# A change to a kernel

A Trainium2 kernel in raw Bass. Each change is traced through the code before it is run; then its result is given, and at the end why.

## The inputs

The reference program's inputs, by name, type and shape:

~~~text
dense_ctx: float32 [2048, 16]
ids: int32 [2048, 40]
tbl_0: float32 [125000, 64]
tbl_1: float32 [1000, 64]
tbl_2: float32 [12500, 64]
tbl_3: float32 [1000, 64]
tbl_4: float32 [125000, 64]
tbl_5: float32 [1250, 64]
tbl_6: float32 [125000, 64]
tbl_7: float32 [1250, 64]
tbl_8: float32 [1000, 64]
tbl_9: float32 [1000, 64]
tbl_10: float32 [1000, 64]
tbl_11: float32 [1000, 64]
tbl_12: float32 [1000, 64]
tbl_13: float32 [1000, 64]
tbl_14: float32 [1000, 64]
tbl_15: float32 [1250, 64]
tbl_16: float32 [1250, 64]
tbl_17: float32 [12500, 64]
tbl_18: float32 [1000, 64]
tbl_19: float32 [1000, 64]
tbl_20: float32 [1250, 64]
tbl_21: float32 [1000, 64]
tbl_22: float32 [1000, 64]
tbl_23: float32 [1250, 64]
tbl_24: float32 [12500, 64]
tbl_25: float32 [12500, 64]
tbl_26: float32 [12500, 64]
tbl_27: float32 [1250, 64]
tbl_28: float32 [1000, 64]
tbl_29: float32 [1000, 64]
tbl_30: float32 [12500, 64]
tbl_31: float32 [1250, 64]
tbl_32: float32 [12500, 64]
tbl_33: float32 [1250, 64]
tbl_34: float32 [1250, 64]
tbl_35: float32 [1250, 64]
tbl_36: float32 [1250, 64]
tbl_37: float32 [1250, 64]
tbl_38: float32 [1250, 64]
tbl_39: float32 [1250, 64]
W_top1: float32 [796, 512]
b_top1: float32 [512]
W_top2: float32 [512, 256]
b_top2: float32 [256]
W_top3: float32 [256, 1]
L0_rec_W: float32 [780, 64, 64]
~~~

## The kernel

This version passes the check below. Parts that the changes do not touch are left out, as marked.

~~~python
import concourse.bass as bass
from concourse import mybir
from contextlib import ExitStack
import itertools
BATCH, FIELDS, DIM = 2048, 40, 64
PAIRS = FIELDS * (FIELDS - 1) // 2
DENSE, H1, H2 = 16, 512, 256
P = 128
CB = 512
CHUNKS = BATCH // CB
SUB = CB // P
T = FIELDS // 2
FT = 4
FF = 2 * FT
ROW_REST = 4
ROW_RING = 3
REDUCE_LAG = 3
VECTOR_RING = 2
VECTOR_EVERY = 5
VECTOR_SPACE = 8
POOL_RING = 2
POOL_EVERY = 5
LEVELS = (32, 16, 8, 4, 2, 1)
TILE = 32
TILES = P // TILE
SUMB = 2
PRING = 6
LAG = 4
UBUF = 3
GRING = 4
SLOT = 4
WRING = 7
PIECE_RING = 3
HUB = FT
SWAP = T
EARLY = 9
EARLY_EVERY = 2
ZTWO = 2
EMB_RING = 14
TSTEPS = T // 2
M1, M2 = H1 // P, H2 // P
TOP_GROUPS = M1 + M2 + 1
TOP_EVERY = 6
TRANSPOSE_LEAD = 2
LANDING = 9
FIELD_STEPS = 4.2
FIRST_PART = 48
SECOND_CHUNK = 130
def pair(i, j):
    return i * FIELDS - i * (i + 1) // 2 + (j - i - 1)
def field(t, half):
    return 2 * HUB + 1 - half if t == SWAP else 2 * t + half
def make_columns():
# ... lines 54 to 68 left out
def banks_of(step):
    return (step[1], step[1] + 1) if step[0] == "half" else (HUB, HUB) if step[0] == "hub" else (step[2], step[2])
def moving(step, h, e):
    if step[0] == "half":
        return step[1] + h if h != e else step[2 + h]
    return step[1 + 2 * h + e] if step[0] == "hub" else step[1]
def fields_of(step, h, e):
    return field(moving(step, h, e), h), field(banks_of(step)[h], e)
RUNS = {0: (((6, 0, 5), (4, 5, 6), (6, 6, 8)), ((7, 0, 6), (5, 6, 8))),
        1: (((4, 0, 4), (2, 4, 5), (0, 5, 6), (2, 6, 8)), ((5, 0, 4), (3, 4, 6), (1, 6, 8)))}
AGAINST = {0: range(FF), 1: [f % FT for f in range(FF)]}
ROW_TILES = list(range(FT, T)) + [0, 1]
def runs_of(t):
    return RUNS[t] if t in RUNS else tuple(((2 * t + h, 0, FF),) for h in (0, 1))
def row_pairs(t):
    out, seen = [], set()
    for runs in runs_of(t):
        for at, first, last in runs:
            for f in AGAINST.get(t, range(FF))[first:last]:
                new = f != at and (at, f) not in seen and (f, at) not in seen and (t not in RUNS or f < at or f == at + 1)
                seen.add((at, f))
                out.append((at, f) if new else None)
    return out
def tiles_used(step):
    if step[0] == "two":
        return tiles_used(step[1]) + tiles_used(step[2])
    if step[0] == "row":
        return sorted({at // 2 for runs in runs_of(step[1]) for at, _, _ in runs})
    tiles = {*banks_of(step), *(moving(step, h, e) for h in (0, 1) for e in (0, 1))}
    return sorted({HUB if t == SWAP else t for t in tiles})
COLUMN_STEPS = make_columns()
ROW_STEPS = [("row", t, s) for t in [1, 0] + ROW_TILES[:-2] for s in range(SUB)]
N_COLUMNS = len(COLUMN_STEPS)
PARTS = 2
def make_whole():
    steps, rows = [], list(ROW_STEPS)
    every = (N_COLUMNS - ROW_REST) / len(rows)
    for m, step in enumerate(COLUMN_STEPS):
        while rows and m >= (len(ROW_STEPS) - len(rows)) * every:
            assert max(tiles_used(rows[0])) <= max(max(tiles_used(x)) for x in COLUMN_STEPS[:m + 1])
            steps.append(rows.pop(0))
        steps.append(step)
    assert not rows
    return steps
def make_first():
# ... lines 114 to 116 left out
        rows = [("row", x[1], q * SUB // PARTS + x[2] // PARTS) for x in ROW_STEPS if x[2] % PARTS == 0]
# ... lines 118 to 125 left out
    return steps
def spread(columns, rows):
    every = (len(columns) + 1) / (len(rows) + 1)
    out = []
    for m in range(len(columns) + 1):
        count = len(rows) if m == len(columns) else min(len(rows), int((m + 1) / every))
        out += rows[sum(x[0] == "row" for x in out):count]
        out += columns[m:m + 1]
    return out
WHOLE = make_whole()
FIRST = make_first()
N = len(WHOLE)
assert len(FIRST) == N
STEPS = [FIRST] + [WHOLE] * (CHUNKS - 1)
COLUMNS = [[n for n, s in enumerate(steps) if s[0] != "row"] for steps in STEPS]
ROWS = [[n for n, s in enumerate(steps) if s[0] == "row"] for steps in STEPS]
assert all(len(x) == N_COLUMNS // (PARTS if c == 0 else 1) * (PARTS if c == 0 else 1) for c, x in enumerate(COLUMNS))
GROUPS = 2
LAST_GROUP = GROUPS - 1
ROW_BLOCK = 2 * GROUPS
ROW_BLOCKS = -(-len(ROW_TILES) * 2 * FF // P)
ZG = ROW_BLOCK + ROW_BLOCKS
LAST_BLOCK = ZG - 1
DENSE_ROW = len(ROW_TILES) * 2 * FF - (ROW_BLOCKS - 1) * P
LASTK = DENSE_ROW + DENSE
assert LASTK <= P
H2_BLOCK = 2
def parts(c):
    return range(PARTS) if c == 0 else range(1)
def samples(c, q):
    width = CB // len(parts(c))
    return slice(q * width, (q + 1) * width)
def blocks_of(c, q):
    count = SUB // len(parts(c))
    return range(q * count, (q + 1) * count)
def part_of(c, n):
    return n * len(parts(c)) // N
def stream(c, q):
    return q if c == 0 else PARTS - 1 + c
STREAMS = stream(CHUNKS - 1, 0) + 1
WSLOTS = N_COLUMNS // SLOT
assert WSLOTS * SLOT == N_COLUMNS
def column_of(c, n):
    return len(parts(c)) * COLUMNS[c].index(n) % N_COLUMNS
def slot_of(c, n):
    return stream(c, part_of(c, n)) * WSLOTS + column_of(c, n) // SLOT
def make_pieces():
    out = []
    for c in range(CHUNKS):
        for n in ROWS[c]:
            x = stream(c, part_of(c, n)), STEPS[c][n][1]
            if x not in out:
                out.append(x)
    return out
PIECES = make_pieces()
PIECE = {x: i for i, x in enumerate(PIECES)}
def piece_of(c, n):
    return PIECE[stream(c, part_of(c, n)), STEPS[c][n][1]]
SLOT_DONE = {slot_of(c, n): c * N + n for c in range(CHUNKS) for n in COLUMNS[c]}
PIECE_DONE = {piece_of(c, n): c * N + n for c in range(CHUNKS) for n in ROWS[c]}
def make_loads():
    out = [(SLOT_DONE.get(x - WRING, -1), 2 * x / WRING, "slot", x) for x in range(STREAMS * WSLOTS)]
    out += [(PIECE_DONE.get(x - PIECE_RING, -1), 2 * x / PIECE_RING - 1, "piece", x) for x in range(len(PIECES))]
    return [x[2:] for x in sorted(out)]
LOADS = make_loads()
Z_FIRST = (0, P // 2)
assert Z_FIRST[1] % (SUMB * PARTS) == 0
def group_at(m):
    return max(g for g in range(GROUPS) if Z_FIRST[g] <= m)
def make_places():
    out, count = [], [0] * GROUPS
    for m, step in enumerate(COLUMN_STEPS):
        g = group_at(m)
        sums = []
        for halves in (((0, 0), (0, 1)), ((1, 0), (1, 1))):
            k = count[g]
            count[g] += 1
            sums += [(h, e, e, k % TILES, k // TILES) for h, e in halves]
        out.append(sums)
    assert max(count) <= P
    return out
PLACES = make_places()
Z_LAST = {}
for m, sums in enumerate(PLACES):
    for h, e, bank, cg, r in sums:
        Z_LAST[group_at(m), bank, cg] = m, h, e
def make_batches():
    out = []
    for c in range(CHUNKS):
        width = len(parts(c))
        batches = []
        for q in parts(c):
            for g in range(GROUPS):
                end = Z_FIRST[g + 1] if g < LAST_GROUP else N_COLUMNS
                for m in range(Z_FIRST[g], end, SUMB * width):
                    batches.append((q, g, range(m, min(m + SUMB * width, end))))
        out.append(batches)
    return out
BATCHES = make_batches()
SUMS_BEFORE = [sum(len(BATCHES[x]) for x in range(c)) for c in range(CHUNKS)]
def last_product(c, j):
    q, _, columns = BATCHES[c][j]
    return (q * N_COLUMNS + columns[-1]) // len(parts(c))
PRODUCT_SUMMED = {}
# ... lines 230 to 233 left out
Z_GROUPS = {}
for c in range(CHUNKS):
    for j, (q, g, _) in enumerate(BATCHES[c]):
        Z_GROUPS[c, g, q] = j
Z_ORDER = list(Z_GROUPS)
TOPS = [(1, m, ZG) for m in range(M1)] + [(2, m, M1) for m in range(M2)] + [(3, 0, M2)]
assert len(TOPS) == TOP_GROUPS
def make_needs():
    needs = {}
    for c in range(CHUNKS):
        for n, s in enumerate(STEPS[c]):
            for t in tiles_used(s):
                needs.setdefault((c, part_of(c, n), t // 2), n)
    return needs
NEEDS = make_needs()
def make_emb_last():
    out = {}
    for c in range(CHUNKS):
        for n, step in enumerate(STEPS[c]):
            for t in tiles_used(step):
                out[c, t // 2] = c * N + n
    return out
EMB_LAST = make_emb_last()
def emb_at(c, t):
    return (c * TSTEPS + t // 2) % EMB_RING * 2 + t % 2
def emb_before(c, i):
    x = c * TSTEPS + i - EMB_RING
    return EMB_LAST[divmod(x, TSTEPS)] if x >= 0 else None
def last_batch_step(c, j):
    return c * N + COLUMNS[c][last_product(c, j)] + LAG
def make_top_steps():
    out = []
    for c in range(1, CHUNKS):
        batches = [j for j in range(len(BATCHES[c])) if j % TOP_EVERY == 0]
        out += [last_batch_step(c, j) for j in batches[:TOP_GROUPS]]
    return out
TOP_STEPS = make_top_steps()
def make_reducers():
    rows = [c * N + n for c in range(CHUNKS) for n in ROWS[c]]
    early = [x for x in rows if x < N // PARTS and max(tiles_used(FIRST[x])) <= EARLY]
    on_vector = set(early[EARLY_EVERY - 1::EARLY_EVERY])
    on_vector.update([x for x in rows if x < N and x not in early][VECTOR_EVERY - 1::VECTOR_EVERY])
    for at in TOP_STEPS:
        on_vector.update([x for x in rows if x <= at and x // N == at // N][-VECTOR_RING:])
    others = [x for x in rows if x >= N and x not in on_vector]
    on_pool = set(others[POOL_EVERY - 1::POOL_EVERY])
    return [x for x in rows if x not in on_vector and x not in on_pool], sorted(on_vector), sorted(on_pool)
ON_SCALAR, ON_VECTOR, ON_POOL = make_reducers()
def reduced_in(c, which):
    return sum(x < (c + 1) * N for x in which)
def issue_step(c, q, f):
    if c == 0 and q == 0:
        return 0
    i, j = f // 4, f % 4
    here = NEEDS[c, q, i]
    before = NEEDS[c, q, i - 1] if i else here - 4
    in_time = c * N + before + j * (here - before) / 4 - 14
    steady = SECOND_CHUNK + FIELD_STEPS * ((c - 1) * FIELDS + f) if c else FIRST_PART + FIELD_STEPS / PARTS * f
    return max(1, int(min(in_time, steady)))
TRANSPOSES = [(c, i, q) for c in range(CHUNKS) for q in parts(c) for i in range(TSTEPS)]
TURN_OF = {x: n for n, x in enumerate(TRANSPOSES)}
# ... lines 295 to 308 left out
GATHERS, RING_USE, GATHERED = make_gathers()
RING_ORDER = list(RING_USE)
def make_order():
# ... lines 312 to 324 left out
    sums = [(c, j) for c in range(CHUNKS) for j in range(len(BATCHES[c]))]
    tops = []
    reduces, turns = [], []
    def add_sum():
        at, j = sums.pop(0)
        out.append(("sum", at, j))
        q, g, _ = BATCHES[at][j]
        if Z_GROUPS[at, g, q] == j:
            out.append(("copy z", at, g, q))
        return at, j
    for c in range(CHUNKS):
        for n in range(N):
# ... lines 337 to 344 left out
            while reduces and reduces[0][0] <= c * N + n:
                _, at, r = reduces.pop(0)
                out.append(("reduce", at, r))
                if c * N + n >= at * N + ROWS[at][-1] and not any(x[1] == at for x in reduces):
                    turns += [(c * N + n + LAG, at, x) for x in (0, 1)]
            while turns and turns[0][0] <= c * N + n:
                out.append(("turn",) + turns.pop(0)[1:])
            while sums and sums[0][0] * N + COLUMNS[sums[0][0]][last_product(*sums[0])] + LAG <= c * N + n:
                at, j = add_sum()
                if j == len(BATCHES[at]) - 1:
                    tops = [("top", at, group) for group in range(TOP_GROUPS)]
                elif tops and j % TOP_EVERY == 0:
                    out.append(tops.pop(0))
    out += [("reduce", at, r) for _, at, r in reduces]
    while sums:
# ... lines 360 to 365 left out
ORDER = make_order()
def make_pool_order():
    out = [(issue_step(c, q, 2 * t + e), "gather", c, q, t, e) for c, q, t in GATHERS for e in (0, 1)]
    for x in ON_POOL:
        place = max([i for i, o in enumerate(out) if o[0] <= x + 1], default=-1) + 1
        out.insert(place, (x + 1, "reduce", x))
    return [o[1:] for o in out]
POOL_ORDER = make_pool_order()
USES = [o for o in ORDER if o[0] in ("pairs", "transpose", "turn", "top")]
BUFFER = {o: i % UBUF for i, o in enumerate(USES)}
BEFORE = {o: USES[i - UBUF] if i >= UBUF else None for i, o in enumerate(USES)}
Z_COPIES = [o[1:] if o[0] == "copy z" else (o[1], ROW_BLOCK + 2 * o[2], 0) for o in ORDER if o[0] in ("copy z", "turn")]
Z_COPY = {x: i + 1 for i, x in enumerate(Z_COPIES)}
def pair_tower(nc, ids, tables, w_pairs, w_rows, dense, w1, b1, w2, b2, w3, y):
    f32 = mybir.dt.float32
    i32, u32 = mybir.dt.int32, mybir.dt.uint32
    ALU = mybir.AluOpType
    ACT = mybir.ActivationFunctionType
    ctx = ExitStack()
    with ctx:
        def sb(name, shape, dt=f32):
            return ctx.enter_context(nc.sbuf_tensor(name, shape, dt))
        def sem(name):
            return ctx.enter_context(nc.semaphore(name))
# ... lines 390 to 397 left out
        row_prod = sb("row_prod", [P, ROW_RING, 2, FF * DIM])
        row_prod_p = sb("row_prod_p", [P, POOL_RING, 2, FF * DIM])
        row_prod_v = sb("row_prod_v", [P, VECTOR_RING, 2, FF * DIM])
        row_sums = sb("row_sums", [P, 2, SUB, ROW_BLOCKS * P])
        z = sb("z", [P, ZG + ZTWO, CB])
        h1 = sb("h1", [P, M1, CB])
        h2 = z[:, H2_BLOCK:H2_BLOCK + M2, :]
        ysb = h1[0:1, 0, :]
        w12s = sb("w12s", [P, 2, ZG, P])
        w3s = sb("w3s", [P, M2])
        b1s = sb("b1s", [P, M1])
        b2s = sb("b2s", [P, M2])
        ident = sb("ident", [P, P])
        band = sb("band", [P, 2 * TILE - 1])
        u = ctx.enter_context(nc.psum_tensor("u", [P, UBUF, 2, CB], f32))
        zacc = ctx.enter_context(nc.psum_tensor("zacc", [P, 2, CB], f32))
        index_loaded = sem("index_loaded")
        rest_loaded = sem("rest_loaded")
        small_loaded = sem("small_loaded")
        w12_loaded = [sem(f"w12_loaded{i}") for i in (0, 1)]
        dense_loaded = sem("dense_loaded")
        ident_made = sem("ident_made")
        band_made = sem("band_made")
        sums_cleared = sem("sums_cleared")
# ... lines 422 to 435 left out
        z_copied = sem("z_copied")
        top_ready = sem("top_ready")
        top_copied = sem("top_copied")
        out_stored = sem("out_stored")
        block = ctx.enter_context(nc.Block())
        def z_blocks(c, q, count=1):
            first = q + (ZG * (c % 2) if q < ZTWO else 0)
            return z[:, first:first + count, :]
        @block.sync
        def _(sp):
            first = len(blocks_of(0, 0)) * FIELDS
            sp.dma_start(index[:, 0:first], ids[:, 0:first]).then_inc(index_loaded, 16)
            for i, (kind, x) in enumerate(LOADS):
                if i == WRING + PIECE_RING:
                    sp.dma_start(index[:, first:], ids[:, first:]).then_inc(rest_loaded, 16)
                if kind == "slot":
                    if x >= WRING:
                        sp.wait_ge(u_ready, SLOT_DONE[x - WRING] + 1)
                    sp.dma_start(weights[:, x % WRING, :, :], w_pairs[x % WSLOTS, :, :, :]).then_inc(w_loaded[x % WRING], 16)
                else:
                    if x >= PIECE_RING:
                        sp.wait_ge(u_ready, PIECE_DONE[x - PIECE_RING] + 1)
                    sp.dma_start(row_weights[:, x % PIECE_RING, :], w_rows[ROW_TILES.index(PIECES[x][1]), :, :]
                                 ).then_inc(piece_loaded[x % PIECE_RING], 16)
        @block.gpsimd
        def _(pool):
            pool.memset(ident[:, :], 0.0).then_inc(ident_made, 1)
            pool.wait_ge(ident_made, 1)
            pool.affine_select(out=ident[:, :], in_=ident[:, :], compare_op=ALU.not_equal, fill=1.0, base=0,
                               pattern=[[-1, P]], channel_multiplier=1).then_inc(ident_made, 1)
            pool.wait_ge(index_loaded, 16)
            def gather(c, q, t, e):
                if (c, q, t, e) == (0, 1, 0, 0):
                    pool.wait_ge(rest_loaded, 16)
                if e == 0 and t < FT:
                    if c >= 2 and t == 0:
                        pool.wait_ge(prod_ready, (c - 2) * N + ROWS[c - 2][-1] + 1)
                    if c >= 2:
                        pool.wait_ge(rows_transposed, TURN_OF[c - 2, t // 2, len(parts(c - 2)) - 1] + 1)
                elif e == 0 and RING_USE[c, q, t] >= GRING:
                    at, part, tile = RING_ORDER[RING_USE[c, q, t] - GRING]
                    pool.wait_ge(rows_transposed, TURN_OF[at, tile // 2, part] + 1)
                if issue_step(c, q, 2 * t + e):
                    pool.wait_ge(prod_ready, issue_step(c, q, 2 * t + e))
                for s in blocks_of(c, q):
                    col = (c * SUB + s) * FIELDS + 2 * t + e
                    if t < FT:
                        to = first_fields[:, c % 2, s, t * P + e * DIM:t * P + (e + 1) * DIM]
                        done = first_gathered[t]
                    else:
                        to = gathered[:, RING_USE[c, q, t] % GRING, s, e * DIM:(e + 1) * DIM]
                        done = rows_gathered[RING_USE[c, q, t] % GRING]
                    pool.indirect_dma_start(
                        out=to, out_offset=None, in_=tables[2 * t + e],
                        in_offset=bass.IndirectOffsetOnAxis(ap=index[:, col:col + 1].bitcast(u32), axis=0),
                    ).then_inc(done, 16)
            def reduce_row(at):
                c, n = divmod(at, N)
                r = ON_POOL.index(at)
                pool.wait_ge(prod_ready, at + 1)
                if c >= 2 and at == min(x for x in ON_POOL if x >= c * N):
                    pool.wait_ge(rows_turned, 2 * (c - 1))
                _, t, s = STEPS[c][n]
                q = 2 * ROW_TILES.index(t) * FF
                x = row_prod_p[:, r % POOL_RING, :, :].rearrange("p h (f d) -> p (h f) d", d=DIM)
                for i, width in enumerate(LEVELS):
                    if i:
                        pool.wait_ge(halved, r * (len(LEVELS) - 1) + i)
                    last = i == len(LEVELS) - 1
                    to = row_sums[:, c % 2, s, q:q + 2 * FF].unsqueeze(2) if last else x[:, :, 0:width]
                    nc.gpsimd.tensor_tensor(to, x[:, :, 0:width], x[:, :, width:2 * width], ALU.add
                                            ).then_inc(rows_reduced_p if last else halved, 1)
            for o in POOL_ORDER:
                if o[0] == "gather":
                    gather(*o[1:])
                else:
                    reduce_row(o[1])
        @block.scalar
        def _(act):
            act.dma_start(w3s[:, :], w3).then_inc(small_loaded, 16)
            act.dma_start(b1s[:, :], b1).then_inc(small_loaded, 16)
            act.dma_start(b2s[:, :], b2).then_inc(small_loaded, 16)
            def load_w12(b):
                if b % (M1 + M2) < M1:
                    act.dma_start(w12s[:, b % 2, :, :], w1[:, b % (M1 + M2), :, :]).then_inc(w12_loaded[b % 2], 16)
                else:
                    act.dma_start(w12s[:, b % 2, 0:M1, :], w2[:, b % (M1 + M2) - M1, :, :]
                                  ).then_inc(w12_loaded[b % 2], 16)
            load_w12(0)
            load_w12(1)
            def copy_emb(c, i, q, o):
                act.wait_ge(rows_transposed, TURN_OF[c, i, q] + 1)
                if emb_before(c, i) is not None:
                    act.wait_ge(prod_ready, emb_before(c, i) + 1)
                at = samples(c, q)
                if i == HUB // 2:
                    if c >= 2:
                        act.wait_ge(prod_ready, (c - 1) * N)
                    for h in (0, 1):
                        to, of = slice((1 - h) * DIM, (2 - h) * DIM), slice(h * DIM, (h + 1) * DIM)
                        nc.scalar.activation(emb_swap[to, c % 2, at], u[of, BUFFER[o], HUB % 2, at], ACT.Copy)
                first = emb_at(c, 2 * i)
                nc.scalar.activation(emb[:, first:first + 2, at], u[:, BUFFER[o], :, at], ACT.Copy).then_inc(emb_ready, 1)
            def copy_z(c, g, q):
                act.wait_ge(sums_done, SUMS_BEFORE[c] + Z_GROUPS[c, g, q] + 1)
                free_z(c, 2 * g)
                at = samples(c, q)
                nc.scalar.activation(z_blocks(c, 2 * g, 2)[:, :, at], zacc[:, :, at], ACT.Copy).then_inc(z_copied, 1)
                if g == LAST_GROUP and q == len(parts(c)) - 1:
                    act.dma_start(z[DENSE_ROW:LASTK, LAST_BLOCK, :], dense[:, c * CB:(c + 1) * CB]
                                  ).then_inc(dense_loaded, 16)
            def free_z(c, q):
                if c and q >= ZTWO:
                    act.wait_ge(top_ready, (c - 1) * TOP_GROUPS +
                                (TOP_GROUPS if H2_BLOCK <= q < H2_BLOCK + M2 else M1))
            def copy_turned(c, x, o):
                act.wait_ge(rows_turned, 2 * c + x + 1)
                first = ROW_BLOCK + 2 * x
                free_z(c, first)
                if x == 0:
                    ins = nc.scalar.activation(z[:, first:first + 2, :], u[:, BUFFER[o], :, :], ACT.Copy)
                else:
                    ins = nc.scalar.activation(z[0:DENSE_ROW, first, :], u[0:DENSE_ROW, BUFFER[o], 0, :], ACT.Copy)
                ins.then_inc(z_copied, 1)
            def reduce_rows(c, n):
                act.wait_ge(prod_ready, c * N + n + 1)
                r = ON_SCALAR.index(c * N + n)
                if c >= 2 and c * N + n == min(x for x in ON_SCALAR if x >= c * N):
                    act.wait_ge(rows_turned, 2 * (c - 1))
                _, t, s = STEPS[c][n]
                slot = r % ROW_RING
                for h in (0, 1):
                    for f in range(FF):
                        q = (2 * ROW_TILES.index(t) + h) * FF + f
                        x = row_prod[:, slot, h, f * DIM:(f + 1) * DIM]
                        last = nc.scalar.activation(x, x, ACT.Copy, accum_out=row_sums[:, c % 2, s, q:q + 1])
                last.then_inc(rows_reduced, 1)
            def copy_top(c, group, o):
                layer, m, _ = TOPS[group]
                acc = u[:, BUFFER[o], 0, :]
                act.wait_ge(top_ready, c * TOP_GROUPS + group + 1)
                if layer == 1:
                    if m == 0:
                        act.wait_ge(small_loaded, 3 * 16)
                        if c:
                            act.wait_ge(out_stored, c * 16)
                    ins = nc.scalar.activation(h1[:, m, :], acc, ACT.Relu, bias=b1s[:, m:m + 1])
                elif layer == 2:
                    ins = nc.scalar.activation(h2[:, m, :], acc, ACT.Relu, bias=b2s[:, m:m + 1])
                else:
                    ins = nc.scalar.activation(ysb, acc[0:1, :], ACT.Copy)
                ins.then_inc(top_copied, 1)
                if group < M1 + M2 and c * (M1 + M2) + group + 2 < CHUNKS * (M1 + M2):
                    load_w12(c * (M1 + M2) + group + 2)
                if layer == 3:
                    act.wait_ge(top_copied, (c + 1) * TOP_GROUPS)
                    act.dma_start(y[:, c * CB:(c + 1) * CB], ysb).then_inc(out_stored, 16)
            for o in ORDER:
                if o[0] == "transpose":
                    copy_emb(o[1], o[2], o[3], o)
# ... lines 596 to 601 left out
                elif o[0] == "top":
                    copy_top(o[1], o[2], o)
            act.wait_ge(out_stored, CHUNKS * 16)
        @block.vector
        def _(dve):
            dve.memset(band[:, :], 0.0).then_inc(band_made, 1)
            dve.wait_ge(band_made, 1)
            dve.memset(band[:, TILE - 1:TILE], 1.0).then_inc(band_made, 1)
            dve.memset(row_sums[:, :, :, ROW_BLOCKS * P - P + DENSE_ROW:], 0.0).then_inc(sums_cleared, 1)
            def multiply(c, n, o):
                step = STEPS[c][n]
                products = u[:, BUFFER[o], :, :]
                q = part_of(c, n)
                dve.wait_ge(u_ready, c * N + n + 1)
                if step[0] == "row":
                    _, t, s = step
# ... lines 618 to 622 left out
                    if c * N + n in ON_VECTOR:
                        r = ON_VECTOR.index(c * N + n)
                        result = row_prod_v[:, r % VECTOR_RING, :, :]
                        if r >= VECTOR_RING:
                            dve.wait_ge(rows_reduced_v, r - VECTOR_RING + 1)
                    elif c * N + n in ON_POOL:
                        r = ON_POOL.index(c * N + n)
                        result = row_prod_p[:, r % POOL_RING, :, :]
                        if r >= POOL_RING:
                            dve.wait_ge(rows_reduced_p, r - POOL_RING + 1)
                    else:
                        r = ON_SCALAR.index(c * N + n)
                        result = row_prod[:, r % ROW_RING, :, :]
                        if r >= ROW_RING:
                            dve.wait_ge(rows_reduced, r - ROW_RING + 1)
                    if n == min(x for x in ROWS[c] if part_of(c, x) == q):
                        for t in range(FT):
                            dve.wait_ge(first_gathered[t], GATHERED[c, q, t] * 16)
                    if len(x.shape) == len(products.shape) and x.shape[1] == 4:
                        result = result.rearrange("p h (i s) -> p (h i) s", i=2)
# ... lines 643 to 645 left out
                if c or m >= PRING:
                    dve.wait_ge(sums_done, PRODUCT_SUMMED[c * N_COLUMNS + m - PRING])
                dve.wait_ge(emb_ready, TURN_OF[c, max(tiles_used(step)) // 2, q] + 1)
                result = prod[:, (c * N_COLUMNS + m) % PRING, :, :]
                if step[0] == "two":
# ... lines 651 to 672 left out
            def reduce_row(c, n):
                dve.wait_ge(prod_ready, c * N + n + 1)
                if c >= 2 and c * N + n == min(x for x in ON_VECTOR if x >= c * N):
                    dve.wait_ge(rows_turned, 2 * (c - 1))
                _, t, s = STEPS[c][n]
                q = 2 * ROW_TILES.index(t) * FF
                x = row_prod_v[:, ON_VECTOR.index(c * N + n) % VECTOR_RING, :, :].rearrange("p h (f d) -> p (h f) d", d=DIM)
                nc.vector.tensor_reduce(row_sums[:, c % 2, s, q:q + 2 * FF], x,
                                        mybir.AxisListType.X, ALU.add).then_inc(rows_reduced_v, 1)
# ... lines 682 to 687 left out
        def _(pe):
            def buffer_free(o):
                last = BEFORE[o]
                if last is None:
                    return
                if last[0] == "pairs":
                    pe.wait_ge(prod_ready, last[1] * N + last[2] + 1)
                elif last[0] == "transpose":
                    pe.wait_ge(emb_ready, TURN_OF[last[1:]] + 1)
                elif last[0] == "turn":
                    pe.wait_ge(z_copied, Z_COPY[last[1], ROW_BLOCK + 2 * last[2], 0])
                else:
                    pe.wait_ge(top_copied, last[1] * TOP_GROUPS + last[2] + 1)
            def transpose_step(c, i, q, b):
                for h in (0, 1):
                    t = 2 * i + h
                    if t < FT:
                        pe.wait_ge(first_gathered[t], GATHERED[c, q, t] * 16)
                    else:
                        ring = RING_USE[c, q, t] % GRING
                        pe.wait_ge(rows_gathered[ring], GATHERED[c, q, t] * 16)
                    for s in blocks_of(c, q):
                        x = first_fields[:, c % 2, s, t * P:(t + 1) * P] if t < FT else gathered[:, ring, s, :]
                        last = nc.tensor.transpose(u[:, b, h, s * P:(s + 1) * P], x, ident[:, :])
                last.then_inc(rows_transposed, 1)
# ... lines 713 to 752 left out
            def sum_step(c, j):
                q, g, columns = BATCHES[c][j]
                pe.wait_ge(prod_ready, c * N + COLUMNS[c][last_product(c, j)] + 1)
                before = Z_ORDER.index((c, g, q)) - 1
                if before >= 0 and (j == 0 or BATCHES[c][j - 1][:2] != (q, g)):
                    pe.wait_ge(z_copied, Z_COPY[Z_ORDER[before]])
                for m in columns:
                    x, i = divmod(q * N_COLUMNS + m, len(parts(c)))
# ... lines 761 to 767 left out
            def turn_rows(c, x, b):
                pe.wait_ge(rows_reduced, reduced_in(c, ON_SCALAR))
                pe.wait_ge(rows_reduced_v, reduced_in(c, ON_VECTOR))
                if c:
                    pe.wait_ge(rows_reduced_p, reduced_in(c, ON_POOL))
                for g in range(2) if x == 0 else range(1):
                    first = (2 * x + g) * P
                    for s in range(SUB):
                        last = nc.tensor.transpose(u[:, b, g, s * P:(s + 1) * P], row_sums[:, c % 2, s, first:first + P],
                                                   ident[:, :])
                last.then_inc(rows_turned, 1)
            def top_group(c, group, b):
                layer, m, count = TOPS[group]
                acc = u[:, b, 0, :]
                if layer == 2 and m == 0:
                    pe.wait_ge(top_copied, c * TOP_GROUPS + M1)
                elif layer == 3:
                    pe.wait_ge(small_loaded, 3 * 16)
                    pe.wait_ge(top_copied, c * TOP_GROUPS + M1 + M2)
                if layer < 3:
                    x = c * (M1 + M2) + group
                    pe.wait_ge(w12_loaded[x % 2], (x // 2 + 1) * 16)
                for q in range(count):
                    if layer == 1:
                        if m == 0:
                            pe.wait_ge(z_copied, Z_COPY[(c, ROW_BLOCK + (q - ROW_BLOCK) // 2 * 2, 0) if q >= ROW_BLOCK
                                                        else (c, q // 2, len(parts(c)) - 1)])
                            if q == LAST_BLOCK:
                                pe.wait_ge(dense_loaded, (c + 1) * 16)
                        rows = LASTK if q == LAST_BLOCK else P
                        last = nc.tensor.matmul(acc, w12s[0:rows, m % 2, q, :], z_blocks(c, q)[0:rows, 0, :],
                                                start=(q == 0), stop=(q == count - 1))
                    elif layer == 2:
                        last = nc.tensor.matmul(acc, w12s[:, (M1 + m) % 2, q, :], h1[:, q, :],
                                                start=(q == 0), stop=(q == count - 1))
                    else:
                        last = nc.tensor.matmul(acc[0:1, :], w3s[:, q:q + 1], h2[:, q, :],
                                                start=(q == 0), stop=(q == count - 1))
                last.then_inc(top_ready, 1)
            pe.wait_ge(ident_made, 2)
            pe.wait_ge(band_made, 2)
            pe.wait_ge(sums_cleared, 1)
            for o in ORDER:
                if o[0] in ("pairs", "transpose", "turn", "top"):
# ... lines 812 to 822 left out
def z_rows():
    out = []
    for m, s in enumerate(COLUMN_STEPS):
        for h, e, bank, cg, r in PLACES[m]:
            row = (2 * group_at(m) + bank) * P + TILE * cg + r
            out.append((row, pair(*sorted(fields_of(s, h, e)))))
    for r, t in enumerate(ROW_TILES):
        out += [(ROW_BLOCK * P + r * 2 * FF + i, pair(*sorted(x))) for i, x in enumerate(row_pairs(t)) if x]
    assert sorted(p for _, p in out) == list(range(PAIRS))
    return out
def kernel(**inputs):
# ... lines 834 to 838 left out
    def given(name, a):
        a = np.ascontiguousarray(a)
        arrays[name] = a
        return nc.dram_tensor(name, a.shape, mybir.dt.from_np(a.dtype), kind="ExternalInput").ap()
    ids = np.asarray(inputs["ids"])
    ids = given("ids", ids.reshape(CHUNKS * SUB, P, FIELDS).transpose(1, 0, 2).reshape(P, -1))
    tables = [given(f"tbl_{f}", np.asarray(inputs[f"tbl_{f}"])) for f in range(FIELDS)]
    w = np.asarray(inputs["L0_rec_W"])
    def matrix(at, other):
        return w[pair(at, other)] if at < other else w[pair(other, at)].T
    w_pairs = np.zeros((2, DIM, N_COLUMNS, P), w.dtype)
# ... lines 850 to 852 left out
    w_pairs = given("w_pairs", w_pairs.reshape(P, WSLOTS, SLOT, P).transpose(1, 0, 2, 3))
    w_rows = np.zeros((len(ROW_TILES), 2, DIM, FF, DIM), w.dtype)
# ... lines 855 to 858 left out
    w_rows = given("w_rows", w_rows.reshape(len(ROW_TILES), P, FF * DIM))
    top1 = np.asarray(inputs["W_top1"])
    w1 = np.zeros((ZG * P, H1), top1.dtype)
    for row, p in z_rows():
        w1[row] = top1[p]
    w1[LAST_BLOCK * P + DENSE_ROW:LAST_BLOCK * P + LASTK] = top1[PAIRS:]
    w1 = given("w_top1", w1.reshape(ZG, P, M1, P).transpose(1, 2, 0, 3))
    w2 = given("w_top2", np.asarray(inputs["W_top2"]).reshape(M1, P, M2, P).transpose(1, 2, 0, 3))
    w3 = given("w_top3", np.asarray(inputs["W_top3"]).reshape(M2, P).T)
    b1 = given("b_top1", np.asarray(inputs["b_top1"]).reshape(M1, P).T)
    b2 = given("b_top2", np.asarray(inputs["b_top2"]).reshape(M2, P).T)
    dense = given("dense", np.asarray(inputs["dense_ctx"]).T)
    y = nc.dram_tensor("y", (BATCH, 1), mybir.dt.float32, kind="ExternalOutput").ap()
    pair_tower(nc, ids, tables, w_pairs, w_rows, dense, w1, b1, w2, b2, w3, y.rearrange("b o -> o b"))
    r = run_bass_kernel_spmd(nc, [arrays], core_ids=[0])
    return r.results[0]["y"]
~~~

## The check

Each version is built for the chip and then run in the instruction-level simulator with its race detector on. The run must end, and the outputs must be finite and agree with the reference within bounds. A version can fail by a data race, a semaphore race, a deadlock, NaN or inf, wrong values, a read of memory that it has not written, or a refusal by the build. The simulator fills memory that was never written with NaN and refuses most reads of bytes that still belong to an earlier tile. The race detector takes semaphore waits and drains, with what follows from them, as order. Queue order serves between TensorE's matmuls and transposes, except in the row-tile case below; on another engine it does not order a compute instruction's write after an earlier compute instruction's read, whatever the distance. It also counts as data races, when nothing orders them, two engines on one PSUM bank and 32-partition quadrant, reads included; two matmuls from different row tiles of one tiling mode into one bank and quadrant; and two Pool instructions in which different Q7 cores both read or both write the same 16 partitions, the cores being counted from each operand's start partition. A wait on an engine's compute instruction covers its earlier compute instructions. Most reads of SBUF or PSUM bytes last written under another tensor's name are refused, padding included.

## Change 1, to the kernel above

~~~diff
--- before.py
+++ after.py
@@ -19,7 +19,7 @@
 VECTOR_EVERY = 5
 VECTOR_SPACE = 8
 POOL_RING = 2
-POOL_EVERY = 5
+POOL_EVERY = 4
 LEVELS = (32, 16, 8, 4, 2, 1)
 TILE = 32
 TILES = P // TILE
@@ -36,16 +36,19 @@
 EARLY = 9
 EARLY_EVERY = 2
 ZTWO = 2
-EMB_RING = 14
+EMB_RING = 12
 TSTEPS = T // 2
 M1, M2 = H1 // P, H2 // P
-TOP_GROUPS = M1 + M2 + 1
-TOP_EVERY = 6
+TOP_GROUPS = M1 // 2 + M2 // 2 + 1
+TOP_EVERY = 12
+TOP_FIRST = 5
+TURN_LAG = 12
 TRANSPOSE_LEAD = 2
-LANDING = 9
-FIELD_STEPS = 4.2
-FIRST_PART = 48
-SECOND_CHUNK = 130
+LANDING = 14
+FIRST_PART = 40
+FIRST_STEPS = 2
+CHUNK_STEPS = {1: (115, 3.9), 2: (280, 4.9), 3: (480, 4.9)}
+POOL_FROM = 275
 def pair(i, j):
     return i * FIELDS - i * (i + 1) // 2 + (j - i - 1)
 def field(t, half):
@@ -148,8 +151,10 @@
 LAST_BLOCK = ZG - 1
 DENSE_ROW = len(ROW_TILES) * 2 * FF - (ROW_BLOCKS - 1) * P
 LASTK = DENSE_ROW + DENSE
-assert LASTK <= P
+assert LASTK <= DIM
 H2_BLOCK = 2
+FULL_ROWS = (ROW_BLOCKS - 1) * P
+DENSE_AT = FULL_ROWS + DENSE_ROW
 def parts(c):
     return range(PARTS) if c == 0 else range(1)
 def samples(c, q):
@@ -236,8 +241,10 @@
     for j, (q, g, _) in enumerate(BATCHES[c]):
         Z_GROUPS[c, g, q] = j
 Z_ORDER = list(Z_GROUPS)
-TOPS = [(1, m, ZG) for m in range(M1)] + [(2, m, M1) for m in range(M2)] + [(3, 0, M2)]
+TOPS = [(1, 0), (1, 2), (2, 0), (3, 0)]
 assert len(TOPS) == TOP_GROUPS
+FULL = ZG - 1
+W12_BLOCKS = 2 * FULL + 1
 def make_needs():
     needs = {}
     for c in range(CHUNKS):
@@ -264,7 +271,7 @@
 def make_top_steps():
     out = []
     for c in range(1, CHUNKS):
-        batches = [j for j in range(len(BATCHES[c])) if j % TOP_EVERY == 0]
+        batches = range(TOP_FIRST, len(BATCHES[c]), TOP_EVERY)
         out += [last_batch_step(c, j) for j in batches[:TOP_GROUPS]]
     return out
 TOP_STEPS = make_top_steps()
@@ -275,7 +282,7 @@
     on_vector.update([x for x in rows if x < N and x not in early][VECTOR_EVERY - 1::VECTOR_EVERY])
     for at in TOP_STEPS:
         on_vector.update([x for x in rows if x <= at and x // N == at // N][-VECTOR_RING:])
-    others = [x for x in rows if x >= N and x not in on_vector]
+    others = [x for x in rows if x >= POOL_FROM and x not in on_vector]
     on_pool = set(others[POOL_EVERY - 1::POOL_EVERY])
     return [x for x in rows if x not in on_vector and x not in on_pool], sorted(on_vector), sorted(on_pool)
 ON_SCALAR, ON_VECTOR, ON_POOL = make_reducers()
@@ -288,7 +295,8 @@
     here = NEEDS[c, q, i]
     before = NEEDS[c, q, i - 1] if i else here - 4
     in_time = c * N + before + j * (here - before) / 4 - 14
-    steady = SECOND_CHUNK + FIELD_STEPS * ((c - 1) * FIELDS + f) if c else FIRST_PART + FIELD_STEPS / PARTS * f
+    begin, every = CHUNK_STEPS[c] if c else (FIRST_PART, FIRST_STEPS)
+    steady = begin + every * f
     return max(1, int(min(in_time, steady)))
 TRANSPOSES = [(c, i, q) for c in range(CHUNKS) for q in parts(c) for i in range(TSTEPS)]
 TURN_OF = {x: n for n, x in enumerate(TRANSPOSES)}
@@ -346,14 +354,14 @@
                 _, at, r = reduces.pop(0)
                 out.append(("reduce", at, r))
                 if c * N + n >= at * N + ROWS[at][-1] and not any(x[1] == at for x in reduces):
-                    turns += [(c * N + n + LAG, at, x) for x in (0, 1)]
+                    turns += [(c * N + n + TURN_LAG, at, x) for x in (0, 1)]
             while turns and turns[0][0] <= c * N + n:
                 out.append(("turn",) + turns.pop(0)[1:])
             while sums and sums[0][0] * N + COLUMNS[sums[0][0]][last_product(*sums[0])] + LAG <= c * N + n:
                 at, j = add_sum()
                 if j == len(BATCHES[at]) - 1:
                     tops = [("top", at, group) for group in range(TOP_GROUPS)]
-                elif tops and j % TOP_EVERY == 0:
+                elif tops and j >= TOP_FIRST and (j - TOP_FIRST) % TOP_EVERY == 0:
                     out.append(tops.pop(0))
     out += [("reduce", at, r) for _, at, r in reduces]
     while sums:
@@ -398,13 +406,13 @@
         row_prod = sb("row_prod", [P, ROW_RING, 2, FF * DIM])
         row_prod_p = sb("row_prod_p", [P, POOL_RING, 2, FF * DIM])
         row_prod_v = sb("row_prod_v", [P, VECTOR_RING, 2, FF * DIM])
-        row_sums = sb("row_sums", [P, 2, SUB, ROW_BLOCKS * P])
+        row_sums = sb("row_sums", [P, 2, SUB, FULL_ROWS + DIM])
         z = sb("z", [P, ZG + ZTWO, CB])
         h1 = sb("h1", [P, M1, CB])
         h2 = z[:, H2_BLOCK:H2_BLOCK + M2, :]
-        ysb = h1[0:1, 0, :]
-        w12s = sb("w12s", [P, 2, ZG, P])
-        w3s = sb("w3s", [P, M2])
+        ysb = h1[:, 0, 0:P]
+        w12s = sb("w12s", [P, 2, W12_BLOCKS, P])
+        w3s = sb("w3s", [P, M2, TILE])
         b1s = sb("b1s", [P, M1])
         b2s = sb("b2s", [P, M2])
         ident = sb("ident", [P, P])
@@ -512,17 +520,21 @@
                     reduce_row(o[1])
         @block.scalar
         def _(act):
-            act.dma_start(w3s[:, :], w3).then_inc(small_loaded, 16)
+            act.dma_start(w3s[:, :, :], w3).then_inc(small_loaded, 16)
             act.dma_start(b1s[:, :], b1).then_inc(small_loaded, 16)
             act.dma_start(b2s[:, :], b2).then_inc(small_loaded, 16)
-            def load_w12(b):
-                if b % (M1 + M2) < M1:
-                    act.dma_start(w12s[:, b % 2, :, :], w1[:, b % (M1 + M2), :, :]).then_inc(w12_loaded[b % 2], 16)
+            def load_dense(c):
+                act.dma_start(row_sums[:, c % 2, :, DENSE_AT:DENSE_AT + DENSE], dense[:, c * SUB:(c + 1) * SUB, :]
+                              ).then_inc(dense_loaded, 16)
+            def load_w12(x):
+                if x % (TOP_GROUPS - 1) < M1 // 2:
+                    act.dma_start(w12s[:, x % 2, :, :], w1[x % (TOP_GROUPS - 1), :, :, :]).then_inc(w12_loaded[x % 2], 16)
                 else:
-                    act.dma_start(w12s[:, b % 2, 0:M1, :], w2[:, b % (M1 + M2) - M1, :, :]
-                                  ).then_inc(w12_loaded[b % 2], 16)
+                    act.dma_start(w12s[:, x % 2, 0:M2 * M1, :], w2).then_inc(w12_loaded[x % 2], 16)
             load_w12(0)
             load_w12(1)
+            load_dense(0)
+            load_dense(1)
             def copy_emb(c, i, q, o):
                 act.wait_ge(rows_transposed, TURN_OF[c, i, q] + 1)
                 if emb_before(c, i) is not None:
@@ -541,13 +553,10 @@
                 free_z(c, 2 * g)
                 at = samples(c, q)
                 nc.scalar.activation(z_blocks(c, 2 * g, 2)[:, :, at], zacc[:, :, at], ACT.Copy).then_inc(z_copied, 1)
-                if g == LAST_GROUP and q == len(parts(c)) - 1:
-                    act.dma_start(z[DENSE_ROW:LASTK, LAST_BLOCK, :], dense[:, c * CB:(c + 1) * CB]
-                                  ).then_inc(dense_loaded, 16)
             def free_z(c, q):
                 if c and q >= ZTWO:
                     act.wait_ge(top_ready, (c - 1) * TOP_GROUPS +
-                                (TOP_GROUPS if H2_BLOCK <= q < H2_BLOCK + M2 else M1))
+                                (TOP_GROUPS if H2_BLOCK <= q < H2_BLOCK + M2 else M1 // 2))
             def copy_turned(c, x, o):
                 act.wait_ge(rows_turned, 2 * c + x + 1)
                 first = ROW_BLOCK + 2 * x
@@ -555,8 +564,11 @@
                 if x == 0:
                     ins = nc.scalar.activation(z[:, first:first + 2, :], u[:, BUFFER[o], :, :], ACT.Copy)
                 else:
-                    ins = nc.scalar.activation(z[0:DENSE_ROW, first, :], u[0:DENSE_ROW, BUFFER[o], 0, :], ACT.Copy)
+                    for h in (0, 1):
+                        ins = nc.scalar.activation(z[h * DIM:(h + 1) * DIM, first, :], u[0:DIM, BUFFER[o], 0, :], ACT.Copy)
                 ins.then_inc(z_copied, 1)
+                if x == 1 and c + 2 < CHUNKS:
+                    load_dense(c + 2)
             def reduce_rows(c, n):
                 act.wait_ge(prod_ready, c * N + n + 1)
                 r = ON_SCALAR.index(c * N + n)
@@ -571,25 +583,27 @@
                         last = nc.scalar.activation(x, x, ACT.Copy, accum_out=row_sums[:, c % 2, s, q:q + 1])
                 last.then_inc(rows_reduced, 1)
             def copy_top(c, group, o):
-                layer, m, _ = TOPS[group]
-                acc = u[:, BUFFER[o], 0, :]
+                layer, first = TOPS[group]
+                acc = u[:, BUFFER[o], :, :]
                 act.wait_ge(top_ready, c * TOP_GROUPS + group + 1)
-                if layer == 1:
-                    if m == 0:
-                        act.wait_ge(small_loaded, 3 * 16)
-                        if c:
-                            act.wait_ge(out_stored, c * 16)
-                    ins = nc.scalar.activation(h1[:, m, :], acc, ACT.Relu, bias=b1s[:, m:m + 1])
-                elif layer == 2:
-                    ins = nc.scalar.activation(h2[:, m, :], acc, ACT.Relu, bias=b2s[:, m:m + 1])
+                if group == 0:
+                    act.wait_ge(small_loaded, 3 * 16)
+                    if c:
+                        act.wait_ge(out_stored, c * 16)
+                if layer < 3:
+                    for m in (0, 1):
+                        to, bias = (h1, b1s) if layer == 1 else (h2, b2s)
+                        ins = nc.scalar.activation(to[:, first + m, :], acc[:, m, :], ACT.Relu,
+                                                   bias=bias[:, first + m:first + m + 1])
                 else:
-                    ins = nc.scalar.activation(ysb, acc[0:1, :], ACT.Copy)
+                    ins = nc.scalar.activation(ysb, acc[:, 0, 0:P], ACT.Copy)
                 ins.then_inc(top_copied, 1)
-                if group < M1 + M2 and c * (M1 + M2) + group + 2 < CHUNKS * (M1 + M2):
-                    load_w12(c * (M1 + M2) + group + 2)
+                next_load = c * (TOP_GROUPS - 1) + group + 2
+                if layer < 3 and next_load < CHUNKS * (TOP_GROUPS - 1):
+                    load_w12(next_load)
                 if layer == 3:
                     act.wait_ge(top_copied, (c + 1) * TOP_GROUPS)
-                    act.dma_start(y[:, c * CB:(c + 1) * CB], ysb).then_inc(out_stored, 16)
+                    act.dma_start(y[c, :, :], ysb[0:P:TILE, :]).then_inc(out_stored, 16)
             for o in ORDER:
                 if o[0] == "transpose":
                     copy_emb(o[1], o[2], o[3], o)
@@ -607,7 +621,7 @@
             dve.memset(band[:, :], 0.0).then_inc(band_made, 1)
             dve.wait_ge(band_made, 1)
             dve.memset(band[:, TILE - 1:TILE], 1.0).then_inc(band_made, 1)
-            dve.memset(row_sums[:, :, :, ROW_BLOCKS * P - P + DENSE_ROW:], 0.0).then_inc(sums_cleared, 1)
+            dve.memset(row_sums[:, :, :, DENSE_AT + DENSE:FULL_ROWS + DIM], 0.0).then_inc(sums_cleared, 1)
             def multiply(c, n, o):
                 step = STEPS[c][n]
                 products = u[:, BUFFER[o], :, :]
@@ -768,41 +782,47 @@
             def turn_rows(c, x, b):
                 pe.wait_ge(rows_reduced, reduced_in(c, ON_SCALAR))
                 pe.wait_ge(rows_reduced_v, reduced_in(c, ON_VECTOR))
-                if c:
+                if reduced_in(c, ON_POOL):
                     pe.wait_ge(rows_reduced_p, reduced_in(c, ON_POOL))
-                for g in range(2) if x == 0 else range(1):
+                if x == 1:
+                    pe.wait_ge(dense_loaded, (c + 1) * 16)
+                for g in range(2 - x):
                     first = (2 * x + g) * P
                     for s in range(SUB):
-                        last = nc.tensor.transpose(u[:, b, g, s * P:(s + 1) * P], row_sums[:, c % 2, s, first:first + P],
-                                                   ident[:, :])
+                        sums = row_sums[:, c % 2, s, first:first + (P if x == 0 else DIM)]
+                        rows = P if x == 0 else DIM
+                        last = nc.tensor.transpose(u[0:rows, b, g, s * P:(s + 1) * P], sums, ident[:, :])
                 last.then_inc(rows_turned, 1)
             def top_group(c, group, b):
-                layer, m, count = TOPS[group]
-                acc = u[:, b, 0, :]
-                if layer == 2 and m == 0:
-                    pe.wait_ge(top_copied, c * TOP_GROUPS + M1)
-                elif layer == 3:
+                layer, first = TOPS[group]
+                x = c * (TOP_GROUPS - 1) + group
+                if layer < 3:
+                    pe.wait_ge(w12_loaded[x % 2], (x // 2 + 1) * 16)
+                if layer == 1:
+                    for m in (0, 1):
+                        for q in range(FULL):
+                            if first + m == 0:
+                                pe.wait_ge(z_copied, Z_COPY[(c, ROW_BLOCK, 0) if q >= ROW_BLOCK else
+                                                            (c, q // 2, len(parts(c)) - 1)])
+                            nc.tensor.matmul(u[:, b, m, :], w12s[:, x % 2, m * FULL + q, :], z_blocks(c, q)[:, 0, :],
+                                             start=(q == 0), stop=False)
+                    if first == 0:
+                        pe.wait_ge(z_copied, Z_COPY[c, ROW_BLOCK + 2, 0])
+                    for m in (0, 1):
+                        half = slice(m * DIM, (m + 1) * DIM)
+                        last = nc.tensor.matmul(u[:, b, m, :], w12s[half, x % 2, 2 * FULL, :], z_blocks(c, FULL)[half, 0, :],
+                                                start=False, stop=True)
+                elif layer == 2:
+                    pe.wait_ge(top_copied, c * TOP_GROUPS + group)
+                    for m, q in itertools.product((0, 1), range(M1)):
+                        last = nc.tensor.matmul(u[:, b, m, :], w12s[:, x % 2, m * M1 + q, :], h1[:, q, :],
+                                                start=(q == 0), stop=(q == M1 - 1))
+                else:
                     pe.wait_ge(small_loaded, 3 * 16)
-                    pe.wait_ge(top_copied, c * TOP_GROUPS + M1 + M2)
-                if layer < 3:
-                    x = c * (M1 + M2) + group
-                    pe.wait_ge(w12_loaded[x % 2], (x // 2 + 1) * 16)
-                for q in range(count):
-                    if layer == 1:
-                        if m == 0:
-                            pe.wait_ge(z_copied, Z_COPY[(c, ROW_BLOCK + (q - ROW_BLOCK) // 2 * 2, 0) if q >= ROW_BLOCK
-                                                        else (c, q // 2, len(parts(c)) - 1)])
-                            if q == LAST_BLOCK:
-                                pe.wait_ge(dense_loaded, (c + 1) * 16)
-                        rows = LASTK if q == LAST_BLOCK else P
-                        last = nc.tensor.matmul(acc, w12s[0:rows, m % 2, q, :], z_blocks(c, q)[0:rows, 0, :],
-                                                start=(q == 0), stop=(q == count - 1))
-                    elif layer == 2:
-                        last = nc.tensor.matmul(acc, w12s[:, (M1 + m) % 2, q, :], h1[:, q, :],
-                                                start=(q == 0), stop=(q == count - 1))
-                    else:
-                        last = nc.tensor.matmul(acc[0:1, :], w3s[:, q:q + 1], h2[:, q, :],
-                                                start=(q == 0), stop=(q == count - 1))
+                    pe.wait_ge(top_copied, c * TOP_GROUPS + group)
+                    for q, g in itertools.product(range(M2), range(SUB)):
+                        last = nc.tensor.matmul(u[g * TILE:(g + 1) * TILE, b, 0, 0:P], w3s[:, q, :],
+                                                h2[:, q, g * P:(g + 1) * P], start=(q == 0), stop=(q == M2 - 1))
                 last.then_inc(top_ready, 1)
             pe.wait_ge(ident_made, 2)
             pe.wait_ge(band_made, 2)
@@ -862,13 +882,22 @@
     for row, p in z_rows():
         w1[row] = top1[p]
     w1[LAST_BLOCK * P + DENSE_ROW:LAST_BLOCK * P + LASTK] = top1[PAIRS:]
-    w1 = given("w_top1", w1.reshape(ZG, P, M1, P).transpose(1, 2, 0, 3))
-    w2 = given("w_top2", np.asarray(inputs["W_top2"]).reshape(M1, P, M2, P).transpose(1, 2, 0, 3))
-    w3 = given("w_top3", np.asarray(inputs["W_top3"]).reshape(M2, P).T)
+    w1 = w1.reshape(ZG, P, M1 // 2, 2, P)
+    pieces = np.zeros((M1 // 2, P, W12_BLOCKS, P), top1.dtype)
+    pieces[:, :, :2 * FULL] = w1[:FULL].transpose(2, 1, 3, 0, 4).reshape(M1 // 2, P, 2 * FULL, P)
+    for m in (0, 1):
+        pieces[:, m * DIM:(m + 1) * DIM, 2 * FULL] = w1[FULL, :DIM, :, m].transpose(1, 0, 2)
+    w1 = given("w_top1", pieces)
+    w2 = np.asarray(inputs["W_top2"]).reshape(M1, P, M2, P).transpose(1, 2, 0, 3)
+    w2 = given("w_top2", w2.reshape(P, M2 * M1, P))
+    w3 = np.zeros((P, M2, TILE), top1.dtype)
+    w3[:, :, 0] = np.asarray(inputs["W_top3"]).reshape(M2, P).T
+    w3 = given("w_top3", w3)
     b1 = given("b_top1", np.asarray(inputs["b_top1"]).reshape(M1, P).T)
     b2 = given("b_top2", np.asarray(inputs["b_top2"]).reshape(M2, P).T)
-    dense = given("dense", np.asarray(inputs["dense_ctx"]).T)
+    dense = np.asarray(inputs["dense_ctx"]).reshape(CHUNKS * SUB, P, DENSE).transpose(1, 0, 2)
+    dense = given("dense", dense)
     y = nc.dram_tensor("y", (BATCH, 1), mybir.dt.float32, kind="ExternalOutput").ap()
-    pair_tower(nc, ids, tables, w_pairs, w_rows, dense, w1, b1, w2, b2, w3, y.rearrange("b o -> o b"))
+    pair_tower(nc, ids, tables, w_pairs, w_rows, dense, w1, b1, w2, b2, w3, y.rearrange("(c s p) o -> c s (p o)", s=SUB, p=P))
     r = run_bass_kernel_spmd(nc, [arrays], core_ids=[0])
     return r.results[0]["y"]
~~~

### Trace

1. The diff, hunk by hunk.
 - Constants: POOL_EVERY 4, EMB_RING 12, TOP_GROUPS 4, TOP_EVERY 12, TOP_FIRST 5, TURN_LAG 12, LANDING 14, new gather pacing, POOL_FROM 275.
 - `row_sums` width becomes FULL_ROWS + DIM, with the dense inputs at DENSE_AT.
 - TOPS has four groups, each using both banks of a `u` buffer in layers 1 and 2.
 - `make_top_steps`, `make_reducers`, `issue_step`, `make_order`: new placements.
 - `ysb`, `w12s`, `w3s`: new shapes.
 - ACT: `load_dense` DMAs into `row_sums` on `dense_loaded`; the dense DMA after `copy_z` is removed; `copy_turned` writes two halves; `copy_top` does two activations.
 - DVE memset moves to the columns after dense.
 - PE: `turn_rows` waits for `dense_loaded`; layer 1 ends in two 64-row matmuls; layer 3 uses four column tiles.
 - Host: layouts of w1, w2, w3, dense and y.

2. Sizes. ROW_TILES has 16 + 2 = 18 tiles, so 18·16 = 288 sums. ROW_BLOCKS = 3, FULL_ROWS = 256, DENSE_ROW = 32, DENSE_AT = 288, LASTK = 48 ≤ 64. ZG = 7, FULL = 6, W12_BLOCKS = 13. Per partition `w12s` grows by 6144 bytes and `w3s` by 248, while `row_sums` shrinks by 2048. The `emb` allocation is among the left-out lines, so the total cannot be formed; a ring of 12 indexes no further than one of 14.

3. Is every byte of block 2 of `row_sums` written before it is transposed? Columns 256–287 come from the reducers, 288–303 from `load_dense`, and 304–319 from `dve.memset(row_sums[:, :, :, DENSE_AT + DENSE:FULL_ROWS + DIM], 0.0)`. PE waits for `sums_cleared`. The three column ranges are disjoint, so DMA and memset do not overlap. Coverage is complete provided the wait for dense really means dense.

4. That wait is `pe.wait_ge(dense_loaded, (c + 1) * 16)` in `turn_rows`, x = 1. What increments it? At its start ACT issues `load_dense(0)` followed at once by `load_dense(1)`. Both end in `.then_inc(dense_loaded, 16)`, and `dense_loaded = sem("dense_loaded")` is one semaphore. No ACT wait stands between the two DMAs.
 For c = 0 PE waits for 16, while up to 32 can arrive from two transfers in flight. Nine increments of the first and seven of the second satisfy it. The Trainium skill's DMA page says that two DMAs in flight on one semaphore can let a wait pass before the first has landed, and that HWDGE completion is not FIFO per issuing engine. Issue order on ACT therefore does not help.

5. Could something else make PE know that load 0 has landed? In `turn_rows` its other waits are on `rows_reduced`, `rows_reduced_v`, and Pool's semaphore when needed. None follows from a dense DMA, and ACT never waits for `dense_loaded`. Elapsed time is not order. The suspicion stands.
 The middle trip: after `copy_turned(0, 1)` ACT issues `load_dense(2)`. For c = 1 PE waits for 32. For c = 3 the wait is for 64, all four loads together, and is sound.

6. Did the removed code have this overlap? There the dense load of chunk c was issued after `copy_z` of the last group, whose `free_z(c, 2)` waited for `top_ready` up to c·TOP_GROUPS. That implied PE had already passed chunk c − 1's dense wait, so only one load was in flight. The early prefetch removes this.

7. Is reuse of `row_sums` by dense safe? `load_dense(c + 2)` follows `act.wait_ge(rows_turned, 2 * c + x + 1)` with x = 1, so the transposes of that parity have read it. That closes.

8. Layer 1's short matmuls: m = 0 reads partitions 0–63 into bank `u[:, b, 0]`, m = 1 reads 64–127 into `u[:, b, 1]`. Do different row tiles meet in one bank? No, the banks differ. `z[h * DIM:(h + 1) * DIM, first, :]` supplies both halves. PE waits for `Z_COPY[c, ROW_BLOCK + 2, 0]`; the increment is on the second activation and covers the first. `start=False` continues the group opened by q = 0.

9. Layer 3: four 32-column outputs at partitions 0, 32, 64, 96 of one bank, q outer. Does `start` for g = 1 clear g = 0's bits? The PSUM page puts the zero region at bank × written quadrants, so the groups are independent. All 128 partitions of columns 0–127 are written before `ysb` copies them. Rows 0, 32, 64, 96 leave for `y[c, :, :]`, shape [4, 128], in sample order.

10. Weights: x = 3c + group, two slots, waits of (x // 2 + 1)·16. `load_w12(x + 2)` follows the top's `top_ready` wait, which proves both that PE read the slot and that its prior load landed. `w12_loaded` is split by slot, so it has no counterpart of step 4. The w1 transpose gives index m·6 + q, and the w2 reshape m·4 + q, as the matmuls use.

11. `top_copied` is 4c + 2 before layer 2 and 4c + 3 before layer 3, matching groups 0–1 and 2. `free_z` with M1 // 2 = 2 waits for both layer 1 groups; the h2 blocks wait for all four. Chunks from 1 on have 62 batches (124 columns in twos), so tops at 5, 17, 29, 41 all fit.

12. Do the turns precede the first top? Rows end near step 190; the reduce and TURN_LAG put the turns near step 10 of the next chunk. Batch 5 ends at column 11, near step 18, plus LAG 4. The order appears to hold. The new gather pacing and the shorter emb ring depend partly on lines of `make_gathers`, `make_order` and `make_columns` that are left out; nothing printed shows a cycle.

13. Weighing: the layouts and PSUM groups trace correctly. The prefetch of two dense loads on one semaphore, with an intermediate wait of 16, is unordered on every schedule, because different increments can meet the wait. It also leaves PE's read of dense bytes unproven, but the ambiguous wait is the root and is met first. The forecast is a semaphore race on `dense_loaded`; what remains uncertain is whether the detector names the resulting data race first.

Verdict before the run: it fails with a semaphore race (chance of passing: 7 in 100).

### Result

The version failed with a semaphore race.

~~~text
SemaphoreRace: PE (I-14407) waits for semaphore $105 dense_loaded >= 16, which can be met by Activation (I-3210) (incremented it to 16) and also by Activation (I-3211) (incremented it to 32): on hardware the wait may pass after either.
~~~

## Trying a fix

Steps 4 and 5 found it: I-3210 and I-3211 are most likely `load_dense(0)` and `load_dense(1)`, and PE's wait is `turn_rows` for c = 0, asking $105 for 16 of 32. Each parity of `row_sums` gets its own semaphore and count.

~~~diff
--- before.py
+++ after.py
@@ -424,5 +424,5 @@
         small_loaded = sem("small_loaded")
         w12_loaded = [sem(f"w12_loaded{i}") for i in (0, 1)]
-        dense_loaded = sem("dense_loaded")
+        dense_loaded = [sem(f"dense_loaded{i}") for i in (0, 1)]
         ident_made = sem("ident_made")
         band_made = sem("band_made")
@@ -526,5 +526,5 @@
             def load_dense(c):
                 act.dma_start(row_sums[:, c % 2, :, DENSE_AT:DENSE_AT + DENSE], dense[:, c * SUB:(c + 1) * SUB, :]
-                              ).then_inc(dense_loaded, 16)
+                              ).then_inc(dense_loaded[c % 2], 16)
             def load_w12(x):
                 if x % (TOP_GROUPS - 1) < M1 // 2:
@@ -786,5 +786,5 @@
                     pe.wait_ge(rows_reduced_p, reduced_in(c, ON_POOL))
                 if x == 1:
-                    pe.wait_ge(dense_loaded, (c + 1) * 16)
+                    pe.wait_ge(dense_loaded[c % 2], (c // 2 + 1) * 16)
                 for g in range(2 - x):
                     first = (2 * x + g) * P
~~~

Loads 0 and 2 now count on one semaphore, 1 and 3 on the other. ACT issues load c + 2 only after `rows_turned` reaches 2c + 2, which follows PE's dense wait for c, so no uncounted increment can meet it. The counts are 16, 16, 32, 32. One semaphore more should fit. The remaining risk is a second fault in the new gather pacing, the shorter `emb` ring or left-out ordering lines, hidden until now. Chance of passing: 88 in 100.

The patched version passed the check.

The run confirms that two counts by parity satisfy the check, for c = 0, 1 and 2 alike, and shows no second fault; the patched version was not run on a chip. The patch cures the fault and adds no wait, so both early dense loads may still be in flight together. It costs one more semaphore. No other printed line needs the same mending.

## Why change 1 failed

The rule that decides is on the Trainium skill's DMA page: engines finish independently, so two DMAs in flight on one semaphore can satisfy a wait before the first has landed. It asks for one semaphore per in-flight slot. Before the change, the wait in `free_z(c, 2)` kept one dense load in flight.

A chip could be harmed as well: by that page PE could transpose dense columns of `row_sums` that had not all landed. How often is not run.

The trace in hindsight. Steps 4 and 5 decided it, and for c = 0 both hold. Step 5 lists c = 1 and c = 3 but passes over c = 2: there the wait is for 48.

Step 12 rests in part on left-out lines. The printed `make_whole` bears out its "Rows end near step 190": 124 columns and 72 rows give N = 196 for a whole chunk, and the last row falls at 190. Where the turns come rests on `make_order`, which is partly left out.

The patched version keeps the layouts, PSUM groups, weight slots and pacing of steps 8 to 12, so the doubts left open there are settled for the simulator. Step 13's doubt about which race is named first is settled by the message.

To carry over. When a change prefetches a second DMA on a semaphore whose waits were written for one load in flight, check that every increment an intermediate wait does not count is ordered after that wait, or after the increments it does count. Where neither holds, add such an order, or give each in-flight slot its own semaphore and count, as here.
